# A change to a kernel

A Trainium2 kernel in Tile. Each change is traced through the code before it is run; then its result is given, and at the end why.

## The kernel

This version passes the check below.

~~~python
from contextlib import ExitStack, nullcontext
import concourse.bass as bass
import concourse.tile as tile
from concourse import mybir
from concourse.masks import make_identity
from concourse._compat import with_exitstack
F32 = mybir.dt.float32
F16 = mybir.dt.float16
BF = mybir.dt.bfloat16
I32 = mybir.dt.int32
U32 = mybir.dt.uint32
AF = mybir.ActivationFunctionType
ALU = mybir.AluOpType
AX = mybir.AxisListType
PSUM = bass.MemoryType.PSUM
P = 128
NCK = 8
LB = P * NCK
NE = 14
XS = 256.0
HS = 4096.0
WS = 4096.0
class Stream:
    def __init__(self, gen, n):
        self.gen, self.n, self.done, self.alive = gen, float(n), 0, True
    def step(self):
        try:
            next(self.gen)
            self.done += 1
        except StopIteration:
            self.alive = False
def merge(streams):
    streams = [s for s in streams if s is not None]
    while True:
        live = [s for s in streams if s.alive]
        if not live:
            return
        min(live, key=lambda s: s.done / s.n).step()
@with_exitstack
def mamba_moe_kernel(
    ctx: ExitStack,
    tc: tile.TileContext,
    x,
    in_w,
    conv_w,
    conv_b,
    norm_w,
    out_w,
    dt_bias,
    a_log,
    d_skip,
    router_w,
    rms_w,
    w1,
    w2,
    rms_ws,
    w1s,
    w2s,
    out,
    segs=None,
):
    nc = tc.nc
    NB = x.shape[0]
    if segs is None:
        segs = [NB // 2, NB - NB // 2]
    seg_lo = [sum(segs[:i]) for i in range(len(segs))]
    seg_of = [i for i, n in enumerate(segs) for _ in range(n)]
    xf = x.rearrange("b l d -> (b l) d")
    of = out.rearrange("b l d -> (b l) d")
    def pool(name, bufs, **kw):
        return ctx.enter_context(tc.tile_pool(name=name, bufs=bufs, **kw))
    cp = pool("const", 1)
    sp = pool("work", 2)
    pp = pool("ps", 1, space=PSUM)
    def psbig(name):
        return pp.tile([P, 2, 512], F32, tag="big", name=name, bufs=1)
    def psm(name):
        return pp.tile([P, 512], F32, tag="m", name=name, bufs=3)
    def mm(o, l, r, start=True, stop=True):
        return nc.tensor.matmul(o, lhsT=l, rhs=r, start=start, stop=stop)
    class Order:
        cur = None
        group = []
        prev = []
    def table(kind, bi):
        ins = bi.ins
        if Order.cur != kind:
            Order.prev, Order.group, Order.cur = Order.group, [], kind
        info = mybir.DependencyInfo(mybir.DependencyClass.NoSync, mybir.DependencyReason.DATA)
        deps = Order.prev if not Order.group else Order.group[:1]
        for d in deps:
            tc.add_manual_dep(ins, d.name, info, reason="activation table order")
        Order.group.append(ins)
        return bi
    def silu(o, i, scale=1.0):
        return table("S", nc.scalar.activation(o, i, AF.Silu, scale=scale))
    def exp(o, i, scale=1.0):
        return table("E", nc.scalar.activation(o, i, AF.Exp, scale=scale))
    ident = cp.tile([P, P], F32, name="ident")
    make_identity(nc, ident)
    cmask = sp.tile([P, P], F32, tag="cq", name="cmask", bufs=3)
    nc.gpsimd.memset(cmask, 1.0)
    nc.gpsimd.affine_select(out=cmask, in_=cmask, compare_op=ALU.is_ge, fill=0.0, base=0, pattern=[[1, P]], channel_multiplier=-1)
    tri_i = cp.tile([P, P], BF, name="tri_i")
    nc.vector.tensor_copy(tri_i, cmask)
    tri_s = cp.tile([P, P], BF, name="tri_s")
    nc.vector.tensor_tensor(tri_s, cmask, ident, ALU.subtract)
    ident_b = cp.tile([P, P], BF, name="ident_b")
    nc.vector.tensor_copy(ident_b, ident)
    negm = cp.tile([P, 4, P], BF, name="negm")
    nc.gpsimd.memset(negm, 0.0)
    nc.gpsimd.affine_select(out=negm, in_=negm, compare_op=ALU.is_ge, fill=-30000.0, base=0, pattern=[[0, 4], [1, P]], channel_multiplier=-1)
    ones = cp.tile([P, P], BF, name="ones")
    nc.vector.memset(ones, 1.0)
    def selector(name, shape, pattern, off):
        t = cp.tile(shape, BF, name=name)
        nc.gpsimd.memset(t, 0.0)
        for s in range(3):
            nc.gpsimd.affine_select(out=t, in_=t, compare_op=ALU.not_equal, fill=1.0, base=-off - 4 * s, pattern=pattern, channel_multiplier=1)
        return t
    NR = 36
    sel_i = selector("sel_i", [NR, 4, P], [[-1, 4], [0, P]], 0)
    sel_j = selector("sel_j", [NR, 4, P], [[-1, 4], [0, P]], 12)
    sel_e = selector("sel_e", [NR, 2, 2, 64], [[-2, 2], [-1, 2], [0, 64]], 24)
    wi_raw = sp.tile([P, 772], F32, tag="act", name="wi_raw", bufs=2)
    nc.sync.dma_start(wi_raw, in_w)
    wi_s = sp.tile([P, 772], F32, tag="act", name="wi_s", bufs=2)
    nc.scalar.activation(wi_s, wi_raw, AF.Copy, scale=WS)
    wi = cp.tile([P, 2, 772], F16, name="wi")
    nc.vector.tensor_copy(wi[:, 0, :], wi_s)
    nc.vector.tensor_tensor(wi[:, 1, :], wi_s, wi[:, 0, :], ALU.subtract)
    cw_raw = cp.tile([P, 4, 4], F32, name="cw_raw")
    for k in range(4):
        nc.scalar.dma_start(cw_raw[:, k, :], conv_w[k].rearrange("(c p) -> p c", p=P))
    cw = cp.tile([P, 4, 4], F32, name="cw")
    nc.vector.tensor_scalar_mul(cw, cw_raw, 1.0 / (XS * WS))
    cb = cp.tile([P, 4], F32, name="cb")
    nc.scalar.dma_start(cb, conv_b.rearrange("(c p) -> p c", p=P))
    dtb = cp.tile([P, 4], F32, name="dtb")
    nc.scalar.dma_start(dtb, dt_bias.partition_broadcast(P))
    alog = cp.tile([P, 4], F32, name="alog")
    nc.scalar.dma_start(alog, a_log.partition_broadcast(P))
    aneg = cp.tile([P, 4], F32, name="aneg")
    exp(aneg, alog)
    nc.vector.tensor_scalar_mul(aneg, aneg, -1.0)
    dvec = cp.tile([P, 2], F32, name="dvec")
    for h in range(4):
        nc.scalar.dma_start(dvec[(h % 2) * 64 : (h % 2) * 64 + 64, h // 2 : h // 2 + 1], d_skip[h : h + 1].partition_broadcast(64))
    nw = cp.tile([P, 2], F32, name="nw")
    nc.scalar.dma_start(nw, norm_w.rearrange("(c p) -> p c", p=P))
    wo = cp.tile([P, 2, P], F32, name="wo")
    nc.scalar.dma_start(wo, out_w.rearrange("(c p) m -> p c m", p=P))
    for q in range(2):
        nc.vector.tensor_scalar_mul(wo[:, q, :], wo[:, q, :], nw[:, q : q + 1])
    wr_s = cp.tile([P, NE], F32, name="wr_s")
    nc.scalar.dma_start(wr_s, router_w)
    nc.vector.tensor_scalar_mul(wr_s, wr_s, WS)
    wr = cp.tile([P, 2, NE], F16, name="wr")
    nc.vector.tensor_copy(wr[:, 0, :], wr_s)
    nc.vector.tensor_tensor(wr[:, 1, :], wr_s, wr[:, 0, :], ALU.subtract)
    rwr = cp.tile([P, NE + 2], F32, name="rwr")
    nc.scalar.dma_start(rwr[:, 0:NE], rms_w.rearrange("e d -> d e"))
    nc.scalar.dma_start(rwr[:, NE : NE + 2], rms_ws.rearrange("e d -> d e"))
    w1sh = cp.tile([P, 2, 2, 256], F16, name="w1sh")
    wdr = tc.dram_tile([NE * P, 512], F32, name="wdr")
    w2sh = cp.tile([P, 2, 2, P], F32, name="w2sh")
    nc.scalar.dma_start(w2sh, w2s.rearrange("e (k p) d -> p e k d", p=P))
    rw4 = cp.tile([P, NE + 2], F32, name="rw4")
    nc.vector.tensor_scalar_mul(rw4, rwr, WS)
    def split_w1(src, ie, hi, lo):
        t = sp.tile([P, 256], F32, tag="wp", name=f"wp{ie}", bufs=2)
        nc.sync.dma_start(t, src)
        nc.scalar.activation(t, t, AF.Copy, scale=rw4[:, ie : ie + 1])
        nc.scalar.copy(hi, t)
        nc.gpsimd.tensor_tensor(lo, t, hi, ALU.subtract)
    def prep_stream():
        for e in range(2):
            split_w1(w1s[e], NE + e, w1sh[:, e, 0, :], w1sh[:, e, 1, :])
            yield
        for e in range(NE):
            w = sp.tile([P, 512], F32, tag="wt", name=f"we{e}", bufs=8)
            wh = w[:, 0:256].bitcast(F16)
            split_w1(w1[e], e, wh[:, 0:256], wh[:, 256:512])
            nc.sync.dma_start(w[:, 256:512].rearrange("p (k d) -> p k d", d=P), w2[e].rearrange("(k p) d -> p k d", p=P))
            nc.sync.dma_start(wdr[e * P : (e + 1) * P, :], w)
            yield
    iota_i = cp.tile([P, NE], I32, name="iota_i")
    nc.gpsimd.iota(iota_i, pattern=[[1, NE]], base=0, channel_multiplier=0)
    iota_e = cp.tile([P, NE], F32, name="iota_e")
    nc.vector.tensor_copy(iota_e, iota_i)
    zrow = cp.tile([P, 256], F16, name="zrow")
    nc.gpsimd.memset(zrow, 0.0)
    slots = cp.tile([P, NB, 2, NCK], F32, name="slots")
    picks = cp.tile([P, NB, 2, NCK], F32, name="picks")
    gates = cp.tile([P, NB, 2, NCK], F32, name="gates")
    lall = cp.tile([P, 2, NCK, NE], F32, name="lall")
    mx8 = cp.tile([P, 2, NCK, 8], F32, name="mx8")
    magic = cp.tile([P, 16], I32, name="magic")
    nc.gpsimd.memset(magic, 0x5F3759DF)
    rtoks = [cp.tile([P, NCK, P], BF, name=f"rtok{i}") for i in range(1)]
    for r in rtoks:
        nc.gpsimd.memset(r, 0.0)
    xbufs, ybufs, caps, bases, ntls = [], [], [], [], []
    for i, n in enumerate(segs):
        ts_ = n * LB
        cap = ts_ + P
        nt = 2 * ts_ // P + NE
        nt += nt % 2
        nrow = NE * cap + (NE + 2) * P
        xb = tc.dram_tile([nrow, 256], F16, name=f"xbuf{i}")
        yb = tc.dram_tile([nt * P, P], F32, name=f"ybuf{i}")
        for k in range(NE + 2):
            z = nc.sync.dma_start(xb[NE * cap + k * P : NE * cap + (k + 1) * P, :], zrow)
            tc.add_to_no_dep_group(f"xb{i}", z.ins)
        xbufs.append(xb)
        ybufs.append(yb)
        caps.append(cap)
        ntls.append(nt)
        be = cp.tile([P, NE], F32, name=f"base{i}")
        nc.vector.tensor_scalar_mul(be, iota_e, float(cap))
        bases.append(be)
    resd = tc.dram_tile([NB * LB, P], F32, name="resd")
    def rsqrt(eng, y, a, n):
        t = sp.tile([P, 16], I32, tag="rsq_i", name="rsq_i", bufs=4)[:, 0:n]
        u = sp.tile([P, 16], F32, tag="rsq_u", name="rsq_u", bufs=4)[:, 0:n]
        nc.vector.tensor_scalar(t, a.bitcast(I32), 1, None, ALU.logical_shift_right)
        nc.vector.tensor_tensor(t, magic[:, 0:n], t, ALU.subtract)
        src = t.bitcast(F32)
        for k in range(3):
            eng.tensor_tensor(u, src, src, ALU.mult)
            eng.tensor_tensor(u, u, a, ALU.mult)
            eng.tensor_scalar(u, u, -0.5, 1.5, ALU.mult, ALU.add)
            eng.tensor_tensor(y, src, u, ALU.mult)
            src = y
    B = [dict() for _ in range(NB)]
    def st1a(b):
        d = B[b]
        xT = sp.tile([P, 2, 2, 4, P], F16, tag="xT", name=f"xT{b}", bufs=3)
        for h in range(2):
            xt = sp.tile([P, 512], F32, tag="cq", name=f"xt{b}_{h}", bufs=3)
            nc.sync.dma_start(
                xt.rearrange("p (c d) -> p c d", d=P), xf[b * LB + h * 512 : b * LB + (h + 1) * 512, :].rearrange("(c p) d -> p c d", p=P)
            )
            x16 = sp.tile([P, 2, 512], F16, tag="x16", name=f"x16_{b}_{h}", bufs=1)
            nc.scalar.activation(x16[:, 0, :], xt, AF.Copy, scale=XS)
            nc.vector.scalar_tensor_tensor(x16[:, 1, :], xt, XS, x16[:, 0, :], ALU.mult, ALU.subtract)
            nc.sync.dma_start_transpose(xT[:, h].rearrange("p s c d -> p (s c) d"), x16.rearrange("p s n -> p (s n)"))
            yield
        d["xT"] = xT
        yield
        pd = psm(f"pdt{b}")
        pdv = pd[:, 0:32].rearrange("p (c h) -> p c h", h=4)
        for c in range(NCK):
            for n, (i, j) in enumerate(((0, 0), (0, 1), (1, 0))):
                mm(pdv[:, c, :], xT[:, c // 4, i, c % 4, :], wi[:, j, 768:772], n == 0, n == 2)
        xd = sp.tile([P, NCK, 4], F32, tag="xd", name=f"xd{b}", bufs=2)
        nc.vector.scalar_tensor_tensor(xd, pdv, 1.0 / (XS * WS), dtb[:, None, :].to_broadcast([P, NCK, 4]), ALU.mult, ALU.add)
        d["xd"] = xd
        yield
    def soft(b):
        d = B[b]
        xd = d["xd"]
        shp = [P, NCK, 4]
        def t(n):
            return sp.tile(shp, F32, tag="sf_" + n, name=f"sf_{n}{b}", bufs=1)
        nab, u = t("nab"), t("u")
        nc.vector.scalar_tensor_tensor(nab, xd, -1.0, xd, ALU.mult, ALU.min)
        exp(u, nab)
        den, rec, s, s2, p = t("den"), t("rec"), t("s"), t("s2"), t("p")
        nc.vector.tensor_scalar_add(den, u, 2.0)
        nc.vector.reciprocal(rec, den)
        nc.vector.tensor_tensor(s, u, rec, ALU.mult)
        nc.vector.tensor_tensor(s2, s, s, ALU.mult)
        nc.vector.tensor_scalar_mul(p, s2, 1.0 / 15.0)
        for k in (13, 11, 9, 7, 5, 3):
            nc.vector.scalar_tensor_tensor(p, p, 1.0 / k, s2, ALU.add, ALU.mult)
        nc.vector.scalar_tensor_tensor(p, p, 1.0, s, ALU.add, ALU.mult)
        mpos = t("mpos")
        nc.vector.tensor_scalar_max(mpos, xd, 0.0)
        dt = sp.tile(shp, F32, tag="dt", name=f"dt{b}", bufs=2)
        nc.vector.scalar_tensor_tensor(dt, p, 2.0, mpos, ALU.mult, ALU.add)
        d["dt"] = dt
        a, r = t("a"), t("r")
        nc.vector.tensor_tensor(a, dt, aneg[:, None, :].to_broadcast(shp), ALU.mult)
        nc.vector.tensor_scalar_max(a, a, -104.0)
        a3 = sp.tile([P, 3, 32], BF, tag="a3", name=f"a3_{b}", bufs=2)
        af, rf = a.rearrange("p c h -> p (c h)"), r.rearrange("p c h -> p (c h)")
        nc.vector.tensor_copy(a3[:, 0, :], af)
        nc.vector.tensor_tensor(rf, af, a3[:, 0, :], ALU.subtract)
        nc.vector.tensor_copy(a3[:, 1, :], rf)
        nc.vector.tensor_tensor(a3[:, 2, :], rf, a3[:, 1, :], ALU.subtract)
        pc = psm(f"pcum{b}")
        for k, w in ((0, tri_i), (1, ones)):
            for n in range(3):
                mm(pc[:, k * 32 : k * 32 + 32], w, a3[:, n, :], n == 0, n == 2)
        cum, tot = (pc[:, k * 32 : k * 32 + 32].rearrange("p (c h) -> p c h", h=4) for k in range(2))
        k3 = sp.tile([P, 3, NCK, 4], F32, tag="k3", name=f"k3_{b}", bufs=1)
        nc.vector.tensor_copy(k3[:, 0], cum)
        nc.vector.tensor_scalar_mul(k3[:, 1], cum, -1.0)
        exp(k3[:, 2], cum)
        wd = t("wd")
        nc.vector.tensor_tensor(wd, tot, k3[:, 0], ALU.subtract)
        ew = sp.tile(shp, F32, tag="ew", name=f"ew{b}", bufs=2)
        exp(ew, wd)
        d["ew"] = ew
        et = sp.tile(shp, F32, tag="et", name=f"et{b}", bufs=2)
        exp(et, tot)
        d["et"] = et
        rt = rtoks[0]
        rv = rt[:, :, 0:NR].rearrange("p c (k s h) -> p s k c h", k=3, s=3)
        r3 = sp.tile([P, 3, NCK, 4], F32, tag="r3", name=f"r3_{b}", bufs=1)
        for k in range(3):
            nc.vector.tensor_copy(rv[:, 0, k], k3[:, k])
            nc.vector.tensor_tensor(r3[:, k], k3[:, k], rv[:, 0, k], ALU.subtract)
            nc.vector.tensor_copy(rv[:, 1, k], r3[:, k])
            nc.vector.tensor_tensor(rv[:, 2, k], r3[:, k], rv[:, 1, k], ALU.subtract)
        rT = sp.tile([P, NCK, P], BF, tag="rT", name=f"rT{b}", bufs=2)
        nc.sync.dma_start_transpose(rT, rt.rearrange("p c r -> p (c r)"))
        d["rT"] = rT
    def decay(b, c):
        d = B[b]
        rT = d["rT"]
        sg = pp.tile([P, 512], F32, tag="seg", name=f"seg{b}_{c}", bufs=1)
        mm(sg, ident_b, negm.rearrange("p h i -> p (h i)"), True, False)
        mm(sg, rT[0:NR, c, :], sel_j.rearrange("p h i -> p (h i)"), False, False)
        for h in range(4):
            mm(sg[:, h * P : (h + 1) * P], sel_i[:, h, :], rT[0:NR, c, :], False, h == 3)
        dm = sp.tile([P, 4, P], F32, tag="dm", name=f"dm{b}_{c}", bufs=8)
        exp(dm.rearrange("p h i -> p (h i)"), sg)
        d.setdefault("D", {})[c] = dm
    def gate_exp(b):
        t = sp.tile([P, NCK, NE], F32, tag="gl", name=f"gl{b}", bufs=1)
        nc.vector.tensor_tensor(t, lall[:, b % 2], mx8[:, b % 2, :, 0:1].to_broadcast([P, NCK, NE]), ALU.subtract)
        exp(t, t)
        z = sp.tile([P, NCK], F32, tag="gz", name=f"gz{b}", bufs=1)
        nc.vector.tensor_reduce(z, t, AX.X, ALU.add)
        e2 = sp.tile([P, NCK], F32, tag="ge", name=f"ge{b}", bufs=1)
        nc.vector.tensor_tensor(e2, mx8[:, b % 2, :, 1], mx8[:, b % 2, :, 0], ALU.subtract)
        exp(e2, e2)
        den = sp.tile([P, NCK], F32, tag="gd", name=f"gd{b}", bufs=1)
        nc.vector.scalar_tensor_tensor(den, z, 1e-9, e2, ALU.mult, ALU.add)
        nc.vector.tensor_scalar_add(den, den, 1.0)
        nc.vector.reciprocal(gates[:, b, 0, :], den)
        nc.vector.tensor_tensor(gates[:, b, 1, :], gates[:, b, 0, :], e2, ALU.mult)
    def proj(b, col):
        xT = B[b]["xT"]
        pb = psbig(f"pj{b}_{col}")
        for h in range(2):
            for n, (i, j) in enumerate(((0, 0), (0, 1), (1, 0))):
                mm(pb[:, h, :], wi[:, j, col : col + P], xT[:, h, i, :, :], n == 0, n == 2)
        return pb.rearrange("p a n -> p (a n)")
    def st1b(b):
        d = B[b]
        xx = [sp.tile([P, LB], F32, tag="xx", name=f"xx{b}_{q}", bufs=5) for q in range(2)]
        bc = [sp.tile([P, LB], F32, tag="bc", name=f"bc{b}_{q}", bufs=4) for q in range(2)]
        d["x"], d["bc"] = xx, bc
        for q, cv in enumerate(xx + bc):
            pb = proj(b, 256 + q * P)
            nc.scalar.activation(cv, pb, AF.Identity, bias=cb[:, q : q + 1], scale=cw[:, 0, q : q + 1])
            yield
            for k in range(1, 4):
                nc.vector.scalar_tensor_tensor(cv[:, k:], pb[:, : LB - k], cw[:, k, q : q + 1], cv[:, k:], ALU.mult, ALU.add)
            silu(cv, cv)
            yield
    def zgate(b, h):
        xT = B[b]["xT"]
        pb = psbig(f"pz{b}_{h}")
        for q in range(2):
            for n, (i, j) in enumerate(((0, 0), (0, 1), (1, 0))):
                mm(pb[:, q, :], wi[:, j, q * P : (q + 1) * P], xT[:, h, i, :, :], n == 0, n == 2)
        sz = sp.tile([P, 2, 512], F32, tag="sz", name=f"sz{b}_{h}", bufs=2)
        silu(sz.rearrange("p q n -> p (q n)"), pb.rearrange("p q n -> p (q n)"), scale=1.0 / (XS * WS))
        return sz
    def ssd(b):
        d = B[b]
        xx, bc, dt, ew, et, rT = d["x"], d["bc"], d["dt"], d["ew"], d["et"], d["rT"]
        eb = sp.tile([P, 2, LB], F32, tag="eb", name=f"eb{b}", bufs=1)
        for q in range(2):
            pb = psbig(f"peb{b}_{q}")
            for h in range(2):
                mm(pb[:, h, :], sel_e[:, q].rearrange("p a b -> p (a b)"), rT[0:NR, 4 * h : 4 * h + 4, :])
            nc.scalar.copy(eb[:, q, :], pb.rearrange("p a n -> p (a n)"))
            yield
        S = None
        for c in range(NCK):
            if c % 4 == 0:
                sz = zgate(b, c // 4)
                yield
            cs = slice(c * P, (c + 1) * P)
            tr = pp.tile([P, 4, P], F32, tag="tr", name=f"tr{b}_{c}", bufs=1)
            for q in range(2):
                nc.tensor.transpose(tr[:, q, :], xx[q][:, cs], ident)
            nc.tensor.transpose(tr[:, 2, :], bc[0][:, cs], ident)
            mm(tr[:, 3, :], bc[0][:, cs], bc[1][:, cs])
            xd = sp.tile([P, 256], F32, tag="xdt", name=f"xdt{b}_{c}", bufs=2)
            nc.vector.tensor_tensor(
                xd.rearrange("p (h k) -> p h k", h=4),
                tr[:, 0:2, :].rearrange("p q (a k) -> p (q a) k", a=2),
                dt[:, c, :, None].to_broadcast([P, 4, 64]),
                ALU.mult,
            )
            bt = sp.tile([P, P], F32, tag="bt", name=f"bt{b}_{c}", bufs=2)
            if c < NCK - 1:
                nc.scalar.copy(bt, tr[:, 2, :])
            m = sp.tile([P, 4, P], F32, tag="mm", name=f"mm{b}_{c}", bufs=2)
            nc.vector.tensor_tensor(m, d["D"][c], tr[:, 3:4, :].to_broadcast([P, 4, P]), ALU.mult)
            yield
            py = pp.tile([P, 4, P], F32, tag="y", name=f"py{b}_{c}", bufs=1)
            for h in range(4):
                mm(py[(h % 2) * 64 : (h % 2) * 64 + 64, h // 2, :], xd[:, h * 64 : (h + 1) * 64], m[:, h, :])
            if c == 0:
                nc.vector.tensor_copy(eb[:, :, cs], py[:, 0:2, :])
            else:
                for q in range(2):
                    mm(py[:, 2 + q, :], S[:, q * P : (q + 1) * P], bc[1][:, cs])
                nc.vector.tensor_tensor(eb[:, :, cs], py[:, 2:4, :], eb[:, :, cs], ALU.mult)
                nc.vector.tensor_tensor(eb[:, :, cs], py[:, 0:2, :], eb[:, :, cs], ALU.add)
            yield
            if c < NCK - 1:
                xs = sp.tile([P, 256], F32, tag="xs", name=f"xs{b}_{c}", bufs=2)
                nc.gpsimd.tensor_tensor(
                    xs.rearrange("p (h k) -> p h k", h=4),
                    xd.rearrange("p (h k) -> p h k", h=4),
                    ew[:, c, :, None].to_broadcast([P, 4, 64]),
                    ALU.mult,
                )
                pu = psm(f"pu{b}_{c}")
                mm(pu[:, 0:256], bt, xs)
                Sn = sp.tile([P, 256], F32, tag="S", name=f"S{b}_{c}", bufs=2)
                if c == 0:
                    nc.scalar.copy(Sn, pu[:, 0:256])
                else:
                    sd = sp.tile([P, 256], F32, tag="sd", name=f"sd{b}_{c}", bufs=2)
                    nc.vector.tensor_tensor(
                        sd.rearrange("p (h k) -> p h k", h=4),
                        S.rearrange("p (h k) -> p h k", h=4),
                        et[:, c, :, None].to_broadcast([P, 4, 64]),
                        ALU.mult,
                    )
                    nc.vector.tensor_tensor(Sn, pu[:, 0:256], sd, ALU.add)
                S = Sn
            yield
            if c % 4 == 3:
                hs = slice((c - 3) * P, (c + 1) * P)
                for q in range(2):
                    nc.vector.scalar_tensor_tensor(xx[q][:, hs], xx[q][:, hs], dvec[:, q : q + 1], eb[:, q, hs], ALU.mult, ALU.add)
                    nc.vector.tensor_tensor(xx[q][:, hs], xx[q][:, hs], sz[:, q, :], ALU.mult)
                yield
    def st3(b):
        d = B[b]
        g = d["x"]
        seg = seg_of[b]
        r = sp.tile([P, NCK, P], F32, tag="r", name=f"r{b}", bufs=1)
        nc.sync.dma_start(r, xf[b * LB : (b + 1) * LB, :].rearrange("(c p) d -> p c d", p=P))
        st = sp.tile([P, NCK, 6], F32, tag="bn", name=f"bn{b}", bufs=2)
        mv = sp.tile([P, NCK, 2], F32, tag="mv", name=f"mv{b}", bufs=2)
        ssq = sp.tile([P, NCK], F32, tag="ssq", name=f"ssq{b}", bufs=2)
        for c in range(NCK):
            cs = slice(c * P, (c + 1) * P)
            pg = psm(f"pg{b}_{c}")
            for q in range(2):
                nc.tensor.transpose(pg[:, q * P : (q + 1) * P], g[q][:, cs], ident)
            nc.scalar.activation(pg[:, 0:256], pg[:, 0:256], AF.Square, accum_out=ssq[:, c : c + 1])
            yield
        rs = sp.tile([P, NCK], F32, tag="rs", name=f"rs{b}", bufs=2)
        nc.vector.tensor_scalar(ssq, ssq, 1.0 / 256, 1e-5, ALU.mult, ALU.add)
        rsqrt(nc.gpsimd, rs, ssq, NCK)
        yield
        for h in range(2):
            po = psm(f"po{b}_{h}")
            for k in range(4):
                c = 4 * h + k
                cs = slice(c * P, (c + 1) * P)
                for q in range(2):
                    mm(po[:, k * P : (k + 1) * P], g[q][:, cs], wo[:, q, :], q == 0, q == 1)
            for k in range(4):
                c = 4 * h + k
                nc.vector.scalar_tensor_tensor(r[:, c, :], po[:, k * P : (k + 1) * P], rs[:, c : c + 1], r[:, c, :], ALU.mult, ALU.add)
                nc.vector.bn_stats(st[:, c, :], r[:, c, :])
                nc.vector.bn_aggr(mv[:, c, :], st[:, c, :])
                yield
        av = sp.tile([P, 2, NCK], F32, tag="av", name=f"av{b}", bufs=2)
        e2 = 1.1920929e-07
        nc.vector.tensor_scalar(av[:, 0, :], mv[:, :, 1], 1.0 + e2, e2 * 1e-5, ALU.mult, ALU.add)
        nc.vector.tensor_scalar_add(av[:, 1, :], mv[:, :, 1], 1e-5)
        ri = sp.tile([P, 2, NCK], F32, tag="ri", name=f"ri{b}", bufs=2)
        rsqrt(nc.gpsimd, ri.rearrange("p a c -> p (a c)"), av.rearrange("p a c -> p (a c)"), 2 * NCK)
        sc = sp.tile([P, 3, NCK], F32, tag="sc", name=f"sc{b}", bufs=2)
        nc.vector.tensor_scalar_mul(sc[:, 0, :], ri[:, 0, :], HS)
        nc.vector.scalar_tensor_tensor(sc[:, 1, :], mv[:, :, 0], -1.0, sc[:, 0, :], ALU.mult, ALU.mult)
        nc.vector.tensor_tensor(sc[:, 2, :], av[:, 0, :], ri[:, 0, :], ALU.mult)
        nc.vector.scalar_tensor_tensor(sc[:, 2, :], sc[:, 2, :], 1.0 / HS, ri[:, 1, :], ALU.mult, ALU.mult)
        yield
        hn16 = sp.tile([P, NCK, 2, P], F16, tag="hn16", name=f"hn16_{b}", bufs=1)
        hnT = sp.tile([P, NCK, 2, P], F16, tag="hnT", name=f"hnT{b}", bufs=1)
        for h in range(2):
            cs = slice(4 * h, 4 * h + 4)
            for c in range(4 * h, 4 * h + 4):
                nc.scalar.activation(r[:, c, :], r[:, c, :], AF.Identity, bias=sc[:, 1, c : c + 1], scale=sc[:, 0, c : c + 1])
            nc.scalar.copy(hn16[:, cs, 0, :], r[:, cs, :])
            nc.gpsimd.tensor_tensor(hn16[:, cs, 1, :], r[:, cs, :], hn16[:, cs, 0, :], ALU.subtract)
            nc.sync.dma_start_transpose(
                hnT[:, cs].rearrange("p c s d -> p (c s) d"), hn16[:, cs].rearrange("p c s d -> p (c s d)")
            )
            yield
        pl = psm(f"pl{b}")
        plv = pl[:, 0 : NCK * NE].rearrange("p (c e) -> p c e", e=NE)
        for c in range(NCK):
            for n, (i, j) in enumerate(((0, 0), (0, 1), (1, 0))):
                mm(plv[:, c, :], hnT[:, c, i, :], wr[:, j, :], n == 0, n == 2)
        lg = lall[:, b % 2]
        nc.vector.scalar_tensor_tensor(
            lg, plv, 1.0 / WS, sc[:, 2, :, None].to_broadcast([P, NCK, NE]), ALU.mult, ALU.mult
        )
        mi = sp.tile([P, NCK, 8], U32, tag="mi", name=f"mi{b}", bufs=2)
        for c in range(NCK):
            nc.vector.max(mx8[:, b % 2, c, :], lg[:, c, :])
            nc.vector.max_index(mi[:, c, :], mx8[:, b % 2, c, :], lg[:, c, :])
        yield
        mf = picks[:, b]
        nc.vector.tensor_copy(mf, mi[:, :, 0:2].rearrange("p c k -> p k c"))
        oh = sp.tile([P, 2, NCK, NE], BF, tag="oh", name=f"oh{b}", bufs=2)
        for k in range(2):
            nc.vector.tensor_tensor(
                oh[:, k],
                iota_e[:, None, :].to_broadcast([P, NCK, NE]),
                mf[:, k, :, None].to_broadcast([P, NCK, NE]),
                ALU.is_equal,
            )
        os_ = sp.tile([P, NCK, NE], BF, tag="os", name=f"os{b}", bufs=2)
        nc.vector.tensor_tensor(os_, oh[:, 0], oh[:, 1], ALU.add)
        pq = psm(f"pq{b}")
        n = NCK * NE
        osf = os_.rearrange("p c e -> p (c e)")
        mm(pq[:, 0:n], tri_s, osf, True, False)
        for k in range(1, NCK):
            mm(pq[:, k * NE : n], ones, osf[:, 0 : n - k * NE], False, k == NCK - 1)
        for c in range(NCK):
            mm(pq[:, n : n + NE], ones, os_[:, c, :], c == 0, c == NCK - 1)
        yield
        base = bases[seg]
        pe = sp.tile([P, NCK, NE], F32, tag="pe", name=f"pe{b}", bufs=2)
        nc.vector.tensor_tensor(
            pe, pq[:, 0:n].rearrange("p (c e) -> p c e", e=NE), base[:, None, :].to_broadcast([P, NCK, NE]), ALU.add
        )
        nc.vector.tensor_tensor(base, base, pq[:, n : n + NE], ALU.add)
        sl = sp.tile([P, 2, NCK, NE], F32, tag="sl", name=f"sl{b}", bufs=1)
        for k in range(2):
            nc.vector.tensor_tensor(sl[:, k], oh[:, k], pe, ALU.mult)
        nc.vector.tensor_reduce(slots[:, b], sl, AX.X, ALU.add)
        si = sp.tile([P, 2, NCK], I32, tag="si", name=f"si{b}", bufs=2)
        nc.vector.tensor_copy(si, slots[:, b])
        yield
        xb = xbufs[seg]
        def scatter(c):
            for k in range(2):
                sci = nc.gpsimd.indirect_dma_start(
                    out=xb,
                    out_offset=bass.IndirectOffsetOnAxis(ap=si[:, k, c : c + 1], axis=0),
                    in_=hn16[:, c].rearrange("p s d -> p (s d)"),
                    in_offset=None,
                )
                tc.declare_no_dep(sci.ins, group=f"xb{seg}", reason="disjoint rows")
                tc.add_to_no_dep_group(f"xb{seg}", sci.ins)
        for h in range(2):
            acts = []
            for e in range(2):
                pb = psbig(f"ps1_{b}_{h}_{e}")
                for k in range(2):
                    for n_, (i, j) in enumerate(((0, 0), (0, 1), (1, 0))):
                        mm(pb[:, k, :], w1sh[:, e, j, k * P : (k + 1) * P], hnT[:, 4 * h : 4 * h + 4, i, :], n_ == 0, n_ == 2)
                a = sp.tile([P, 2, 512], F32, tag="act", name=f"act{b}_{h}_{e}", bufs=2)
                silu(a.rearrange("p k n -> p (k n)"), pb.rearrange("p k n -> p (k n)"), scale=1.0 / (HS * WS))
                acts.append(a)
                scatter(4 * h + 2 * e)
                yield
            ps = psm(f"ps2_{b}_{h}")
            for c in range(4):
                for e in range(2):
                    for k in range(2):
                        mm(ps[:, c * P : (c + 1) * P], acts[e][:, k, c * P : (c + 1) * P], w2sh[:, e, k, :], e + k == 0, e + k == 2)
                if c % 2 == 1:
                    scatter(4 * h + c)
                yield
            for c in range(4):
                cc = 4 * h + c
                nc.vector.scalar_tensor_tensor(r[:, cc, :], r[:, cc, :], sc[:, 2, cc : cc + 1], ps[:, c * P : (c + 1) * P], ALU.mult, ALU.add)
            nc.sync.dma_start(
                resd[b * LB + h * 512 : b * LB + (h + 1) * 512, :].rearrange("(c p) d -> p c d", p=P), r[:, 4 * h : 4 * h + 4, :]
            )
            yield
    def seg_table(i):
        cap, nt, xb = caps[i], ntls[i], xbufs[i]
        bi = sp.tile([1, NE], I32, tag="tb_bi", name=f"tb_bi{i}", bufs=1)
        nc.vector.tensor_copy(bi, bases[i][0:1, :])
        for e in range(NE):
            rv = nc.sync.value_load(bi[0:1, e : e + 1], min_val=e * cap, max_val=(e + 1) * cap - P)
            z = nc.sync.dma_start(xb[bass.ds(rv, P), :], zrow)
            tc.declare_no_dep(z.ins, group=f"xb{i}", reason="disjoint rows")
            tc.add_to_no_dep_group(f"xb{i}", z.ins)
        cnt = sp.tile([P, NE], F32, tag="tb_cnt", name=f"tb_cnt{i}", bufs=1)
        nc.vector.scalar_tensor_tensor(cnt, iota_e, -float(cap), bases[i], ALU.mult, ALU.add)
        ci = sp.tile([P, NE], I32, tag="tb_ci", name=f"tb_ci{i}", bufs=1)
        nc.vector.tensor_scalar_add(ci, cnt, 127.0)
        nc.vector.tensor_scalar(ci, ci, 7, None, ALU.logical_shift_right)
        ntp = sp.tile([P, NE], F32, tag="tb_ntf", name=f"tb_ntf{i}", bufs=1)
        nc.vector.tensor_copy(ntp, ci)
        one = sp.tile([P, NE], F32, tag="tb_one", name=f"tb_one{i}", bufs=1)
        nc.vector.memset(one, 1.0)
        tcp = sp.tile([P, NE], F32, tag="tb_tcum", name=f"tb_tcum{i}", bufs=1)
        nc.vector.tensor_tensor_scan(tcp, one, ntp, 0.0, ALU.mult, ALU.add)
        delta = sp.tile([P, NE], F32, tag="tb_delta", name=f"tb_delta{i}", bufs=1)
        nc.vector.tensor_tensor(delta, tcp, ntp, ALU.subtract)
        nc.vector.tensor_scalar_mul(delta, delta, float(P))
        nc.vector.scalar_tensor_tensor(delta, iota_e, -float(cap), delta, ALU.mult, ALU.add)
        ntf, tcum = ntp[0:1, :], tcp[0:1, :]
        ki = sp.tile([1, nt], I32, tag="tb_ki", name=f"tb_ki{i}", bufs=1)
        nc.gpsimd.iota(ki, pattern=[[1, nt]], base=0, channel_multiplier=0)
        kf = sp.tile([1, nt], F32, tag="tb_kf", name=f"tb_kf{i}", bufs=1)
        nc.vector.tensor_copy(kf, ki)
        cmp = sp.tile([1, nt, NE], F32, tag="cmp", name=f"cmp{i}", bufs=1)
        bshape = [1, nt, NE]
        nc.vector.tensor_tensor(cmp, tcum[:, None, :].to_broadcast(bshape), kf[:, :, None].to_broadcast(bshape), ALU.is_le)
        ek = sp.tile([1, nt], F32, tag="tb_ek", name=f"tb_ek{i}", bufs=1)
        nc.vector.tensor_reduce(ek, cmp, AX.X, ALU.add)
        nc.vector.tensor_tensor(cmp, cmp, ntf[:, None, :].to_broadcast(bshape), ALU.mult)
        sk = sp.tile([1, nt], F32, tag="tb_sk", name=f"tb_sk{i}", bufs=1)
        nc.vector.tensor_reduce(sk, cmp, AX.X, ALU.add)
        nc.vector.tensor_tensor(sk, kf, sk, ALU.subtract)
        nc.vector.tensor_scalar_mul(sk, sk, float(P))
        nc.vector.scalar_tensor_tensor(sk, ek, float(cap), sk, ALU.mult, ALU.add)
        trow = sp.tile([1, nt], I32, tag="tb_trow", name=f"tb_trow{i}", bufs=1)
        nc.vector.tensor_copy(trow, sk)
        texp = sp.tile([1, nt], I32, tag="tb_texp", name=f"tb_texp{i}", bufs=1)
        nc.vector.tensor_scalar(ek, ek, float(NE - 1), float(P), ALU.min, ALU.mult)
        nc.vector.tensor_copy(texp, ek)
        return trow, texp, delta
    def tiles(i, tab):
        trow, texp, _ = tab
        cap, nt, xb, yb = caps[i], ntls[i], xbufs[i], ybufs[i]
        rmax = NE * cap + (NE + 1) * P
        last = []
        for t in range(0, nt, 2):
            p1 = psm(f"p1_{i}_{t}")
            ws = []
            for k in range(2):
                with tc.issue_after(last[-6].ins) if len(last) >= 6 else nullcontext():
                    rv = nc.sync.value_load(trow[0:1, t + k : t + k + 1], min_val=0, max_val=rmax)
                    ev = nc.sync.value_load(texp[0:1, t + k : t + k + 1], min_val=0, max_val=(NE - 1) * P)
                w = sp.tile([P, 512], F32, tag="wt", name=f"wt{i}_{t}_{k}", bufs=8)
                nc.sync.dma_start(w, wdr[bass.ds(ev, P), :])
                hT = sp.tile([P, 2, P], F16, tag="hT", name=f"hT{i}_{t}_{k}", bufs=8)
                last.append(nc.sync.dma_start_transpose(hT, xb[bass.ds(rv, P), :]))
                ws.append(w)
                wh = w[:, 0:256].bitcast(F16)
                for h in range(2):
                    for n, (a, j) in enumerate(((0, 0), (0, 1), (1, 0))):
                        mm(p1[:, (2 * k + h) * P : (2 * k + h + 1) * P], wh[:, j * 256 + h * P : j * 256 + (h + 1) * P], hT[:, a, :], n == 0, n == 2)
            a = sp.tile([P, 4, P], F32, tag="ract", name=f"ra{i}_{t}", bufs=3)
            silu(a.rearrange("p k n -> p (k n)"), p1, scale=1.0 / (HS * WS))
            yield
            p2 = psm(f"p2_{i}_{t}")
            for k in range(2):
                w2t = ws[k][:, 256:512]
                for h in range(2):
                    mm(p2[:, k * P : (k + 1) * P], a[:, 2 * k + h, :], w2t[:, h * P : (h + 1) * P], h == 0, h == 1)
            y = sp.tile([P, 2, P], F32, tag="yt", name=f"yt{i}_{t}", bufs=4)
            nc.scalar.copy(y.rearrange("p k d -> p (k d)"), p2[:, 0:256])
            nc.sync.dma_start(yb[t * P : (t + 2) * P, :].rearrange("(k p) d -> p k d", p=P), y)
            yield
    def comb(b, delta):
        seg = seg_of[b]
        yb = ybufs[seg]
        st = sp.tile([P, NCK, 6], F32, tag="bn", name=f"cbn{b}", bufs=2)
        mv = sp.tile([P, NCK, 2], F32, tag="mv", name=f"cmv{b}", bufs=2)
        bshape = [P, 2 * NCK, NE]
        oh = sp.tile(bshape, F32, tag="sl", name=f"coh{b}", bufs=1)
        nc.vector.tensor_tensor(
            oh,
            iota_e[:, None, :].to_broadcast(bshape),
            picks[:, b].rearrange("p k c -> p (k c)")[:, :, None].to_broadcast(bshape),
            ALU.is_equal,
        )
        nc.vector.tensor_tensor(oh, oh, delta[:, None, :].to_broadcast(bshape), ALU.mult)
        df = sp.tile([P, 2 * NCK], F32, tag="df", name=f"df{b}", bufs=1)
        nc.vector.tensor_reduce(df, oh, AX.X, ALU.add)
        si = sp.tile([P, 2, NCK], I32, tag="csi", name=f"csi{b}", bufs=2)
        nc.vector.tensor_tensor(si.rearrange("p k c -> p (k c)"), df, slots[:, b].rearrange("p k c -> p (k c)"), ALU.add)
        for h in range(2):
            q = sp.tile([P, 4, P], F32, tag="cq", name=f"cq{b}_{h}", bufs=3)
            tok = slice(b * LB + h * 512, b * LB + (h + 1) * 512)
            nc.sync.dma_start(q, resd[tok, :].rearrange("(c p) d -> p c d", p=P))
            for k in range(4):
                c = 4 * h + k
                for j in range(2):
                    yg = sp.tile([P, P], F32, tag=f"yg{j}", name=f"yg{b}_{c}_{j}", bufs=3)
                    nc.gpsimd.indirect_dma_start(
                        out=yg, out_offset=None, in_=yb, in_offset=bass.IndirectOffsetOnAxis(ap=si[:, j, c : c + 1], axis=0)
                    )
                    nc.vector.scalar_tensor_tensor(q[:, k, :], yg, gates[:, b, j, c : c + 1], q[:, k, :], ALU.mult, ALU.add)
                nc.vector.bn_stats(st[:, c, :], q[:, k, :])
                nc.vector.bn_aggr(mv[:, c, :], st[:, c, :])
                yield
            hs = slice(4 * h, 4 * h + 4)
            sc = sp.tile([P, 3, 4], F32, tag="csc", name=f"csc{b}_{h}", bufs=2)
            nc.vector.tensor_scalar_add(sc[:, 0, :], mv[:, hs, 1], 1e-5)
            rsqrt(nc.gpsimd, sc[:, 1, :], sc[:, 0, :], 4)
            nc.vector.scalar_tensor_tensor(sc[:, 2, :], mv[:, hs, 0], -1.0, sc[:, 1, :], ALU.mult, ALU.mult)
            for k in range(4):
                nc.scalar.activation(q[:, k, :], q[:, k, :], AF.Identity, bias=sc[:, 2, k : k + 1], scale=sc[:, 1, k : k + 1])
            nc.sync.dma_start(of[tok, :].rearrange("(c p) d -> p c d", p=P), q)
            yield
    def combs(i, delta):
        for b in range(seg_lo[i], seg_lo[i] + segs[i]):
            yield from comb(b, delta)
    def S_(f, b, n):
        return Stream(f(b), n) if 0 <= b < NB else None
    pend = []
    for s in range(-2, NB + 2):
        if 0 <= s + 1 < NB:
            soft(s + 1)
        if 0 <= s < NB:
            for c in range(NCK):
                decay(s, c)
        if 0 <= s - 2 < NB:
            gate_exp(s - 2)
        streams = [S_(ssd, s, 36), S_(st1b, s + 1, 11), S_(st1a, s + 2, 5), S_(st3, s - 1, 46)]
        if s == -2:
            streams.append(Stream(prep_stream(), NE + 2))
        for i in range(len(segs)):
            if s == seg_lo[i] + segs[i] + 1:
                tab = seg_table(i)
                def run(i=i, tab=tab):
                    yield from tiles(i, tab)
                    yield from combs(i, tab[2])
                streams.append(Stream(run(), ntls[i] + 10 * segs[i]))
        merge(streams)
_INS = [
    "L0_attn_x",
    "L0_attn_in_proj_w",
    "L0_attn_conv_w",
    "L0_attn_conv_b",
    "L0_attn_norm_w",
    "L0_attn_out_proj_w",
    "L0_attn_dt_bias",
    "L0_attn_A_log",
    "L0_attn_D",
    "L0_ffn_router_w",
    "L0_ffn_rms_w",
    "L0_ffn_w1",
    "L0_ffn_w2",
    "L0_ffn_rms_w_s",
    "L0_ffn_w1_s",
    "L0_ffn_w2_s",
]
def kernel(**inputs):
    import numpy as np
    import concourse.bacc as bacc
    from concourse.bass_utils import run_bass_kernel_spmd
    nc = bacc.Bacc("TRN2", target_bir_lowering=False, num_devices=1)
    arrays, args = {}, []
    for name in _INS:
        a = np.ascontiguousarray(inputs[name])
        arrays[f"in_{name}_dram"] = a
        args.append(nc.dram_tensor(f"in_{name}_dram", a.shape, mybir.dt.from_np(a.dtype), kind="ExternalInput").ap())
    shape = inputs["L0_attn_x"].shape
    args.append(nc.dram_tensor("out_0_dram", shape, F32, kind="ExternalOutput").ap())
    with tile.TileContext(nc) as tc:
        mamba_moe_kernel(tc, *args)
    r = run_bass_kernel_spmd(nc, [arrays], core_ids=[0])
    return r.results[0]["out_0_dram"]
~~~

## The check

Each version is built for the chip and then run in the instruction-level simulator with its race detector on. The run must end, and the outputs must be finite and agree with the reference within bounds. A version can fail by a data race, a semaphore race, a deadlock, NaN or inf, wrong values, a read of memory that it has not written, or a refusal by the build. The simulator fills memory that was never written with NaN and refuses most reads of bytes that still belong to an earlier tile. Tile gives a tile its slot at its first write; tiles of one tag take their slots in the order in which the code first writes them, while other ready work may be reordered; a deadlock over slots is found when the kernel is built.

## Change 1, to the kernel above

~~~diff
--- before.py
+++ after.py
@@ -640,34 +640,63 @@
         cap, nt, xb, yb = caps[i], ntls[i], xbufs[i], ybufs[i]
         rmax = NE * cap + (NE + 1) * P
         last = []
-        for t in range(0, nt, 2):
-            p1 = psm(f"p1_{i}_{t}")
+        G = 4
+        def regs(t):
+            n8 = min(2 * G, nt - t)
+            with tc.issue_after(last[-2].ins) if len(last) >= 2 else nullcontext():
+                return tuple(
+                    nc.values_load_multi_w_load_instructions(
+                        tb[0:1, t : t + n8],
+                        engines=[mybir.EngineType.SP],
+                        min_val=0,
+                        max_val=mx,
+                        skip_runtime_bounds_check_because="the table is built on chip and clamped to this range",
+                    )[1]
+                    for tb, mx in ((trow, rmax), (texp, (NE - 1) * P))
+                )
+        for t0 in range(0, nt, G):
+            g = min(G, nt - t0)
+            if t0 % (2 * G) == 0:
+                rvs, evs = regs(t0)
+            xg = sp.tile([P, G, 2, P], F16, tag="xg", name=f"xg{i}_{t0}", bufs=2)
+            hT = sp.tile([P, G, 2, P], F16, tag="hT", name=f"hT{i}_{t0}", bufs=3)
             ws = []
-            for k in range(2):
-                with tc.issue_after(last[-6].ins) if len(last) >= 6 else nullcontext():
-                    rv = nc.sync.value_load(trow[0:1, t + k : t + k + 1], min_val=0, max_val=rmax)
-                    ev = nc.sync.value_load(texp[0:1, t + k : t + k + 1], min_val=0, max_val=(NE - 1) * P)
-                w = sp.tile([P, 512], F32, tag="wt", name=f"wt{i}_{t}_{k}", bufs=8)
-                nc.sync.dma_start(w, wdr[bass.ds(ev, P), :])
-                hT = sp.tile([P, 2, P], F16, tag="hT", name=f"hT{i}_{t}_{k}", bufs=8)
-                last.append(nc.sync.dma_start_transpose(hT, xb[bass.ds(rv, P), :]))
+            for k in range(g):
+                nc.sync.dma_start(xg[:, k].rearrange("p s d -> p (s d)"), xb[bass.ds(rvs[(t0 + k) % (2 * G)], P), :])
+            tr_ = nc.sync.dma_start_transpose(
+                hT[:, 0:g].rearrange("p k s d -> p (k s) d"), xg[:, 0:g].rearrange("p k s d -> p (k s d)")
+            )
+            last.append(tr_)
+            for k in range(g):
+                w = sp.tile([P, 512], F32, tag="wt", name=f"wt{i}_{t0}_{k}", bufs=8)
+                nc.sync.dma_start(w, wdr[bass.ds(evs[(t0 + k) % (2 * G)], P), :])
                 ws.append(w)
-                wh = w[:, 0:256].bitcast(F16)
-                for h in range(2):
-                    for n, (a, j) in enumerate(((0, 0), (0, 1), (1, 0))):
-                        mm(p1[:, (2 * k + h) * P : (2 * k + h + 1) * P], wh[:, j * 256 + h * P : j * 256 + (h + 1) * P], hT[:, a, :], n == 0, n == 2)
-            a = sp.tile([P, 4, P], F32, tag="ract", name=f"ra{i}_{t}", bufs=3)
-            silu(a.rearrange("p k n -> p (k n)"), p1, scale=1.0 / (HS * WS))
-            yield
-            p2 = psm(f"p2_{i}_{t}")
-            for k in range(2):
-                w2t = ws[k][:, 256:512]
-                for h in range(2):
-                    mm(p2[:, k * P : (k + 1) * P], a[:, 2 * k + h, :], w2t[:, h * P : (h + 1) * P], h == 0, h == 1)
-            y = sp.tile([P, 2, P], F32, tag="yt", name=f"yt{i}_{t}", bufs=4)
-            nc.scalar.copy(y.rearrange("p k d -> p (k d)"), p2[:, 0:256])
-            nc.sync.dma_start(yb[t * P : (t + 2) * P, :].rearrange("(k p) d -> p k d", p=P), y)
-            yield
+            for t in range(0, g, 2):
+                p1 = psm(f"p1_{i}_{t0}_{t}")
+                for k in range(2):
+                    wh = ws[t + k][:, 0:256].bitcast(F16)
+                    for h in range(2):
+                        for n, (a, j) in enumerate(((0, 0), (0, 1), (1, 0))):
+                            mm(
+                                p1[:, (2 * k + h) * P : (2 * k + h + 1) * P],
+                                wh[:, j * 256 + h * P : j * 256 + (h + 1) * P],
+                                hT[:, t + k, a, :],
+                                n == 0,
+                                n == 2,
+                            )
+                a = sp.tile([P, 4, P], F32, tag="ract", name=f"ra{i}_{t0}_{t}", bufs=3)
+                silu(a.rearrange("p k n -> p (k n)"), p1, scale=1.0 / (HS * WS))
+                yield
+                p2 = psm(f"p2_{i}_{t0}_{t}")
+                for k in range(2):
+                    w2t = ws[t + k][:, 256:512]
+                    for h in range(2):
+                        mm(p2[:, k * P : (k + 1) * P], a[:, 2 * k + h, :], w2t[:, h * P : (h + 1) * P], h == 0, h == 1)
+                y = sp.tile([P, 2, P], F32, tag="yt", name=f"yt{i}_{t0}_{t}", bufs=4)
+                nc.scalar.copy(y.rearrange("p k d -> p (k d)"), p2[:, 0:256])
+                tt = t0 + t
+                nc.sync.dma_start(yb[tt * P : (tt + 2) * P, :].rearrange("(k p) d -> p k d", p=P), y)
+                yield
     def comb(b, delta):
         seg = seg_of[b]
         yb = ybufs[seg]
@@ -715,8 +744,16 @@
             yield from comb(b, delta)
     def S_(f, b, n):
         return Stream(f(b), n) if 0 <= b < NB else None
-    pend = []
-    for s in range(-2, NB + 2):
+    plan = []
+    for i, n in enumerate(segs):
+        first = seg_lo[i] + n + 1
+        span = min(n, NB + 2 - first) if i < len(segs) - 1 else 1
+        plan.append((first, max(span, 1)))
+    back = []
+    class Part:
+        def __init__(self, st, n):
+            self.st, self.left = st, n
+    for s in range(-2, NB + 3):
         if 0 <= s + 1 < NB:
             soft(s + 1)
         if 0 <= s < NB:
@@ -727,14 +764,39 @@
         streams = [S_(ssd, s, 36), S_(st1b, s + 1, 11), S_(st1a, s + 2, 5), S_(st3, s - 1, 46)]
         if s == -2:
             streams.append(Stream(prep_stream(), NE + 2))
-        for i in range(len(segs)):
-            if s == seg_lo[i] + segs[i] + 1:
+        for i, (first, span) in enumerate(plan):
+            if s == first:
                 tab = seg_table(i)
-                def run(i=i, tab=tab):
-                    yield from tiles(i, tab)
-                    yield from combs(i, tab[2])
-                streams.append(Stream(run(), ntls[i] + 10 * segs[i]))
-        merge(streams)
+                back.append(Part(tiles(i, tab), (span, ntls[i] + 1)))
+                back.append(Part(combs(i, tab[2]), (span, 10 * segs[i] + 1)))
+                back[-1].after = back[-2]
+        quota = []
+        now = list(back)
+        for pt in now:
+            if getattr(pt, "after", None) in now:
+                if s < NB + 1:
+                    continue
+            k, left = pt.left
+            n = -(-left // k) if s < NB + 1 else left
+            quota.append((pt, n))
+            pt.left = (max(k - 1, 1), left - n)
+            if pt.left[1] <= 0:
+                back.remove(pt)
+        def run(pt, n):
+            for _ in range(n):
+                try:
+                    next(pt.st)
+                except StopIteration:
+                    return
+                yield
+        if s < NB + 1:
+            streams += [Stream(run(pt, n), n) for pt, n in quota]
+            merge(streams)
+        else:
+            merge(streams)
+            for pt, n in quota:
+                for _ in run(pt, n):
+                    pass
 _INS = [
     "L0_attn_x",
     "L0_attn_in_proj_w",
~~~

### Trace

1. Hunks.
 - `tiles`: table loads become `regs(t)`, 8 row and 8 expert values at once, on SP. Four plain DMAs fill `xg` (new tag, [P,4,2,P] F16, 2 bufs). One SBUF-to-SBUF transpose fills `hT` (now [P,4,2,P], 3 bufs, was 8 of [P,2,P]). `wt` is still 8 slots, filled four per group. Pair maths, `p1`, `p2`, `yt` get new indices.
 - Driver: `plan`, `back`, `Part`. Loop bound grows to NB+3.
 - Driver body: `tiles` and `combs` are separate parts spread over steps by quota; `combs` waits for `tiles`; the tail runs unmerged.

2. Quota by hand. NB is not printed; 8 serves as a trial: segs 4 and 4, ts 4096, nt = 64+14 = 78. `plan` = (5, 4), (9, 1). At s=5, `tiles` 0 has left 79: n=20, then 20, 20, 19 at s=8. `tiles` yields twice per pair, 39 pairs, 78 yields, so the 79th `next` ends it. Does `combs` 0 begin early? `now` is copied before removal, so at s=8 `after` is still in `now` and `continue` is taken. It runs whole at s=9: 41 nexts against 4×10 yields. At s=9 the remaining order is `combs` 0, `tiles` 1, `combs` 1, each with all its left. s=10 does nothing. `None in now` is False for tiles. No work is lost.

3. Are inputs ready at those steps? `seg_table(0)` at s=5 follows `st3(3)` at s=4; `seg_table(1)` at s=9 follows `st3(7)` at s=8. `gate_exp(7)` runs at s=9 before the back parts. `resd` and `yb` writers are traced earlier, and Tile tracks them. Closed.

4. Group indices. t0=0: `rvs` has 8, index k=0..3. t0=4: 4..7. t0=8: reload. t0=72: n8 = min(8, 6) = 6; t0=76: g=2, indices 4 and 5. In range. `yb` rows use `tt = t0 + t`; the last is 76..77, inside nt*P.

5. Layout. `xg[tok, k, s, d]` is flattened to 256 per k; the transpose gives `hT[d, k, s, tok]` because column block (k s) becomes the middle dimension. `hT[:, t + k, a, :]` is [128 d, 128 tok], the earlier operand. With g=2 only `xg[:, 0:2]` is written and read, and `hT[:, 0:2]` likewise. placeholder That page also warns of transposes on two streams; every transpose here is issued by `nc.sync`, one stream. The rows read from `xb` are the rows read before: scattered rows, the zeros at each base, and the zeros past NE*cap. No unwritten bytes appear.

6. Does the transpose read `xg` before its loads land? These are tracked tiles: four writers, one reader, so Tile inserts the waits. Reads of `xb` are not declared no-dep, so they follow scatters and zero writes.

7. Space, for NB=8, bytes per partition. Constants come to 19,728. Work tags without `hT` and `xg` total 176,320, the largest being `xx` 20,480, `wt` 16,384, `dm` 16,384, `bc` 16,384 and `xT` 12,288. `hT` 3×2048 = 6,144 and `xg` 2×2048 = 4,096. Total 206,288 against about 212,992 usable (208 KiB on the skill's SBUF page). It fits with about 6.7 KB. A larger NB raises the table tags; at 16 the same sum gives 212,944, about at the limit, too close to call. NB is unprinted, so some doubt remains. PSUM tags: big 2 banks, m 3, seg 1, tr 1, y 1 = 8, unchanged.

8. Slots within `tiles`. The third `xg` needs the first, read by an earlier transpose. The fourth `hT` needs group 0's matmuls, traced before. `wt` #9 needs #1, last read by `p2` of group 0, also traced before. `p1` and `p2` are evacuated before their yields, so no "m" slot is held over a yield. `ract` crosses a yield but only `tiles` uses it. All these waits point backwards.

9. Slots across segments. `seg_table(0)` makes `delta` with tag `tb_delta`, bufs=1. At s=9, `seg_table(1)` writes `nc.vector.tensor_tensor(delta, tcp, ntp, ALU.subtract)` into the same slot, yet `combs` 0 is traced after it and still reads delta 0. Does this deadlock? Delta 1's first write waits for delta 0's release, which waits for `oh*delta` of combs 0 to 3.

10. Following those readers. coh0 (`sl`, one buffer) needs the last `st3` `sl`, which is done. coh1 needs `df` of comb 0, and `df`, `csi` and `cq` advance through gathers of `yb` 0, loads of `resd`, and gates. None of them reads anything of `seg_table(1)`. Merged streams at s=9 are all None for NB=8, so no tile of `sl`, `df`, `csi`, `yg`, `cq`, `bn`, `mv` or `rsq` is first written between by an instruction dependent on delta 1. `combs` 0 is also traced before `tiles` 1 and `combs` 1. No edge returns from delta 1 to these readers: the wait points forward in the code but forms no cycle. Other ready work may be reordered ahead of a write awaiting a slot, so the combs pass it. Delta 0 keeps its slot until its readers finish, so no stale read arises.

11. The other one-buffer table tiles: `trow` and `texp` of segment 0 were last read by `regs(72)`, traced by s=8, before `seg_table(1)`. `cmp` and the rest die inside `seg_table`.

12. Register pressure on SP. `regs(8)` is issued after `last[-2]`, the t0=0 transpose, so rows 0..3 are spent. Live values are about 4 rows, up to 8 experts, and 16 new: 28, more than before. The Trainium skill does not state the count of registers. The NoSync edge points to an earlier SP instruction, so it closes no cycle. The clamped `texp` and bounded `trow` stay inside `max_val`, so the skipped check is harmless.

13. Activation table order: silus of `tiles` fall into the S groups behind the `soft`, `decay` and `gate_exp` exps of their step, always after what they depend on. Their inputs do not need later exps.

14. Weighing. The riskiest new access is `combs` 0 reading delta 0 after `seg_table(1)` has claimed the one `tb_delta` slot; step 10 closes it, since the comb readers need nothing from delta 1. Remaining doubts are register count and the unprinted NB. The forecast is a pass.

Verdict before the run: it passes the check (chance of passing: 70 in 100).

### Result

The version passed the check.

## Why change 1 passed

A near version produced NaN or inf:

~~~text
NonfiniteError: ybuf0_185 has 2304 nan elements, 14.0625% of the runs that the gather moves
~~~

From that version to this one:

~~~diff
--- before.py
+++ after.py
@@ -772,6 +772,7 @@
                 back[-1].after = back[-2]
         quota = []
-        for pt in list(back):
-            if getattr(pt, "after", None) is not None and pt.after in back:
+        now = list(back)
+        for pt in now:
+            if getattr(pt, "after", None) in now:
                 if s < NB + 1:
                     continue
~~~

The easiest place to break is the hand-over from `tiles` to `combs`. With the trace's trial of NB = 8 (NB is not printed), `tiles` 0 takes its last 19 nexts at s=8 and `back.remove(pt)` drops it inside the same loop. The next entry is `combs` 0. Because `now = list(back)` was taken before any removal, `getattr(pt, "after", None) in now` is still true, `continue` runs, and `combs` 0 waits for s=9, after every `yb` write is in the code.

The near version tested `pt.after in back`, the live list. The removal had just made that false, so `combs` 0 received a quota in the same step (11 of 41 at span 4) and `merge` interleaved it with the unfinished `tiles` 0. By the trial numbers, 60 of 78 tiles were then stored. A gather from `yb` placed in the code before the remaining stores has no earlier write of those rows to depend on and can read unwritten DRAM.

The message fits: it names `ybuf0`, and 2304 of 128×128 = 16384 elements is 14.0625%, exactly 18 whole rows of 128. The deciding rule comes from the code and the check's NaN fill. In the last step with work, s = NB+1, the plain loop over `quota` keeps tiles before combs.

On a chip. No chip run of this version is shown, and a pass in the simulator leaves that open.

The trace in hindsight. The forecast was right. Step 2 decided it: "`now` is copied before removal" is the real protection, and step 3's closure for `yb` rests on it. Step 14 nevertheless ranks `tb_delta` as the riskiest access; the near version shows the hand-over was more fragile. One figure is slightly off: step 7's constants are 16 bytes low, since `wi` takes 3,088 bytes, which the 32-byte padding used for the other tiles makes 3,104. The constants are 19,744, and the conclusion that it fits stands. Recounted: quotas 20, 20, 20, 19; 41 nexts against 40 yields; 206,304 bytes at NB = 8 and 212,960 at 16, against about 212,800. The pass settles the doors of space, `tb_delta` and registers for the NB run. Step 12 rested on an unknown register count, and steps 2 and 7 on a trial NB.

To carry over. When a producer and its consumer become separately scheduled generators, check whether the "producer finished" test reads a list that the same pass edits, since a consumer emitted before the producer's last store gets no dependency on it.
